# A change to a kernel

A Trainium2 kernel in raw Bass. Each change is traced through the code before it is run; then its result is given, and at the end why.

## The inputs

From the reference program:

~~~python
kernel_name = 'mk_flamingo_gated_d2_seqx_r2_f53e9f'
~~~

The reference program's inputs, by name, type and shape:

~~~text
x: float32 [8, 512, 512]
ctx_1024: float32 [8, 120, 512]
mask_BxS2_ik0: int32 [8, 120]
g_xattn: float32 [2]
g_ffn: float32 [2]
L0_xattn_W_q: float32 [512, 512]
L0_xattn_W_k: float32 [512, 512]
L0_xattn_W_v: float32 [512, 512]
L0_xattn_W_o: float32 [512, 512]
L0_ffn_Wc: float32 [512, 32, 4]
L0_ffn_bc: float32 [32, 4]
L0_ffn_W1: float32 [32, 4, 512, 32]
L0_ffn_b1: float32 [32, 4, 32]
L0_ffn_W2: float32 [32, 4, 512, 32]
L0_ffn_b2: float32 [32, 4, 512]
L1_xattn_Wq: float32 [512, 512]
L1_xattn_bq: float32 [512]
L1_xattn_Wk: float32 [512, 512]
L1_xattn_bk: float32 [512]
L1_xattn_Wv: float32 [512, 512]
L1_xattn_bv: float32 [512]
L1_xattn_Wo: float32 [512, 512]
L1_xattn_bo: float32 [512]
L1_ffn_W_r: float32 [512, 512]
L1_ffn_W_k: float32 [512, 512]
L1_ffn_W_v: float32 [512, 512]
L1_ffn_mu_r: float32 [512]
L1_ffn_mu_k: float32 [512]
~~~

## The kernel

This version passes the check below. Parts that the changes do not touch are left out, as marked.

~~~python
from collections import namedtuple
from contextlib import ExitStack
import concourse.bass as bass
import numpy as np
from concourse import mybir
ALU = mybir.AluOpType
ACT = mybir.ActivationFunctionType
AX = mybir.AxisListType
F32 = mybir.dt.float32
F32R = mybir.dt.float32r
I32 = mybir.dt.int32
P = 128
B, T, D = 8, 512, 512
S2 = 120
H, DK = 16, 32
C = D // P
NT = T // P
HJ = P // DK
ES, EF, G = 128, 32, 32
NG = B * T // G
GB = T // G
GT = P // G
NTILE = B * NT
# ... lines 24 to 30 left out
def f(ap):
    return ap.bitcast(F32)
EARLY_BYTES = 56800
KB = 1024
X_SPAN = 24 * KB + 32
# ... lines 36 to 45 left out
FFN_ROOMS = [("a1_wqh", (0, 16 * KB), "f_wh0 f_wl0"), ("a1_pr", (0, 16 * KB), "f_wh1 f_wl1"),
# ... lines 47 to 51 left out
             ("a1_pvs", (0, 4 * KB), "f_tmp"), ("e_b1", (0, 400), "f_mu f_gate f_stats f_mv f_mark f_ve f_rstd")]
HALF = B // 2
# ... lines 54 to 61 stand in the diff
Prepared = namedtuple("Prepared", "load_x load_weight load_constants high_parts low_parts tanh_gate power first_token "
                                  "mixes_low transposed mixes_high norm_first mixes_first transposes banks_back")
class Place:
    def __init__(self, nc, start, end):
        self.nc, self.here, self.end, self.at = nc, start, end, {}
    def __call__(self, name, shape, dt=F32):
        at = -(-self.here // 32) * 32
        self.here = at + 4 * int(np.prod(shape[1:]))
        assert self.here <= self.end, (name, self.here - self.end)
        self.at[name] = at
        return self.nc.alloc_sbuf_tensor_at(name, shape, dt, offset=at)
    def over(self, name, shape, other, dt=F32):
        return self.nc.alloc_sbuf_tensor_at(name, shape, dt, offset=self.at[other])
class Steps:
    def __init__(self, eng, sem, base=0):
        self.eng, self.sem, self.base, self.n = eng, sem, base, 0
# ... lines 78 to 80 left out
    def link(self, ins):
        self.count(ins)
        self.eng.wait_ge(self.sem, self.base + self.n)
# ... lines 84 to 97 left out
def three_passes(pe, out, lhs, rhs, ready=None):
    for c in range(C):
# ... lines 100 to 102 left out
        pe.matmul(out, ah, bh, start=(c == 0), stop=False)
# ... lines 104 to 110 stand in the diff
    w_hl = [(sb(f"kv_wh{i}", [P, C, D], F32R), sb(f"kv_wl{i}", [P, C, D], F32R)) for i in range(3)]
# ... lines 112 to 117 left out
    kh, kl = sb("kv_kh", [P, NK, HALF], F32R), sb("kv_kl", [P, NK, HALF], F32R)
    vo, bvm = sb("kv_vo", [S2, NV, D + 1]), sb("kv_bvm", [S2, 2, D])
    bk, bv = sb("kv_bk", [P, C]), sb("kv_bv", [S2, D])
# ... lines 121 to 128 stand in the diff
    w_in = [sem(f"kv_w_in{i}") for i in range(4)]
    hi_done, lo_done = sem("kv_hi_done"), sem("kv_lo_done")
    k_hi, k_lo, v_done = sem("kv_k_hi"), sem("kv_k_lo"), sem("kv_v_done")
# ... lines 132 to 139 stand in the diff
        units += [(1, "k", u), (1, "v", u - 2)]
    units += [(1, "v", 6), (1, "v", 7)]
    assert sorted(units) == [(lay, kind, u) for lay in range(2) for kind in "kv" for u in range(8)]
# ... lines 143 to 151 stand in the diff
    def stand_in(kind, u):
        return u - 1 if kind == "k" and u else 7 if kind == "v" and u == 5 else None
    def sync(sp):
        def load_w(i):
# ... lines 156 to 164 stand in the diff
            sp.wait_ge(k_lo, n + 1)
            sp.dma_start(kh_d[lay][rows, cols], f(kh[:, n % NK, :])).then_inc(k_st[n % NK], 16)
            sp.dma_start(kl_d[lay][rows, cols], f(kl[:, n % NK, :])).then_inc(k_st[n % NK], 16)
# ... lines 168 to 183 left out
        for n, (lay, kind, u) in enumerate(units):
# ... lines 185 to 190 left out
            elif not lay:
# ... lines 192 to 203 stand in the diff
            if n == 18:
# ... lines 205 to 211 stand in the diff
                following.load_output_weight(sp)
        for i in range(NK):
# ... lines 214 to 221 stand in the diff
        steps.link(pool.memset(vo[:, :, D:D + 1], 1.0))
# ... lines 223 to 232 stand in the diff
                pool.wait_ge(held_done, 1)
# ... lines 234 to 237 left out
                pool.tensor_tensor(kept[:, k], kraw[:, k], held[:, half * HALF:(half + 1) * HALF],
                                   ALU.mult).then_inc(kept_done, 1)
            j = norm_after(n)
# ... lines 241 to 246 stand in the diff
            for c in range(C):
                act.activation(wh[SLOT[i]][:, c], raw[SLOT[i]][:, c], ACT.Copy).then_inc(hi_done, 1)
# ... lines 249 to 257 left out
        for n, (lay, kind, u) in enumerate(units):
# ... lines 259 to 267 left out
            elif kind == "k":
                act.wait_ge(bias_in, 32)
                act.wait_ge(full[n % NB], n // NB + 1)
                if u >= NK:
# ... lines 272 to 294 stand in the diff
        def low_parts(hi, lo, whole, before):
            for c in range(C):
                dve.wait_ge(hi_done, before + c + 1)
                dve.tensor_tensor(lo[:, c], whole[:, c], f(hi[:, c]), ALU.subtract).then_inc(lo_done, 1)
# ... lines 299 to 323 left out
        def norm(j):
# ... lines 325 to 331 left out
            for t in range(NT):
                ins = dve.bn_aggr(mv[:, t, :], stats[:, t, :])
# ... lines 334 to 340 stand in the diff
        for n, (lay, kind, u) in enumerate(units):
# ... lines 342 to 347 left out
            if kind == "k" and not lay:
                dve.wait_ge(k_hi, u + 1)
                if u >= NK:
# ... lines 351 to 379 stand in the diff
            if n:
# ... lines 381 to 394 left out
            else:
                cols = slice(u * S2, (u + 1) * S2)
                last = three_passes(pe, bank[n % NB][0:S2, :],
# ... lines 398 to 405 stand in the diff
    return Engines(sync, gpsimd, scalar, vector, tensor), banks_read
# ... lines 407 to 409 left out
        self.before = {name: at for place in before for name, at in place.at.items()}
# ... lines 411 to 414 left out
        for of, (skip, size), names in self.rooms:
# ... lines 416 to 420 left out
    def over(self, name, shape, other, dt=F32):
        return self.nc.alloc_sbuf_tensor_at(name, shape, dt, offset=self.at[other])
class Uses:
    def __init__(self, before, turn, last, after=(), first=None):
        self.before, self.turn, self.last, self.after = before, turn, last, after
        self.first = turn if first is None else first
    def n(self, i, kind, k):
        known = i is None or isinstance(i, int)
        names = {None: self.before, 0: self.first, B - 1: self.last, B: self.after}.get(i, self.turn) \
            if known else self.turn
        at = [x for x, name in enumerate(names) if name == kind][k]
        if i is None:
            return at
        at += len(self.before)
        if known and i == 0:
            return at
# ... lines 437 to 451 stand in the diff
        V = Uses(["ln1"] + ["q"] * 2, ["pv"] * C + ["q"] * 2 + ["o"] * 2, ["pv"] * C + ["o"] * 2)
        W = Uses(["merge"] * 2 + ["ln1"] + ["q"] * 2, ["merge"] * 2 + ["q"] * 2 + ["o"] * 2, ["o"] * 2)
        TB = Uses(["merge"] * 2 + ["ln1"] + ["max"] * 8 + ["mt"], ["merge"] * 2 + ["mt"], [])
    M = Uses([] if route else ["ln1"] + ["max"] * 8, ["sum"], ["sum"])
    XS = 3 if merge else 2
    TQ = T // 4
    WV = (("w", W), ("v", V))
    TW = (("t", TB), ("w", W))
    MT = (("m", M), ("t", TB))
    FOUR = (*TW, ("v", V), ("m", M))
    n_ = lambda s: f"a{lay}_{s}"
    shapes = dict(
        wqh=([P, C, D], F32R), wql=([P, C, D], F32R), woh=([P, C, D], F32R), wol=([P, C, D], F32R),
        kl=([P, C, S2], F32R), mpick=([P, C, S2], F32R), kbd=([P, C, HJ * S2], F32R), vals=([S2, D + 1], F32),
        pick=([S2, C, C, DK], F32), bc=([P, C, C, P], F32R), mx=([P, NT, HJ, DK], F32), ident=([P, P], F32),
        mhalf=([P, NT], F32), gate=([P, 2], F32), part=([P, 1], F32), stats=([P, NT, 6], F32), mv=([P, NT, 2], F32),
# ... lines 468 to 474 stand in the diff
    small = "ident mhalf gate part stats mv mark ve rstd"
    tile = {}
    def allot(place, these):
        for n in these.split():
# ... lines 479 to 486 stand in the diff
    wqh, wql, woh, wol, kl, mpick, kbd, v, pick, bc, mx, ident, mhalf, gate, part, stats, mv, mark, ve, rstd, qh, ql, \
        xth, xtl, pr, ath, atl, pvs, mt, rs, rx, xn, xs = (tile[n] for n in (
# ... lines 489 to 491 left out
    if merge:
# ... lines 493 to 507 stand in the diff
    full, free = {k: sem(n_("full_" + k)) for k in names}, {k: sem(n_("free_" + k)) for k in names}
    x_in, x_st = sem(n_("x_in")), sem(n_("x_st"))
    k_in, kbd_in, v_in = sem(n_("k_in")), sem(n_("kbd_in")), sem(n_("v_in"))
# ... lines 511 to 513 left out
    const = sem(n_("const"))
    e_hi, e_lo, gated = sem(n_("e_hi")), sem(n_("e_lo")), sem(n_("gated"))
    ve_done, rstd_done = sem(n_("ve_done")), sem(n_("rstd_done"))
    xt_hi, q_hi, a_hi, a_lo = (sem(n_(s)) for s in ("xt_hi", "q_hi", "a_hi", "a_lo"))
# ... lines 518 to 524 stand in the diff
        bo_gated, bo_added, sums_done = sem(n_("bo_gated")), sem(n_("bo_added")), sem(n_("sums_done"))
        rp_in, permb_in = [sem(n_(f"rp_in{t}")) for t in range(NT)], sem(n_("permb_in"))
# ... lines 527 to 532 stand in the diff
        with eng.Fori(begin, B - last) as i:
            turn(i)
        for i in range(B - last, B):
            turn(i)
    rows = lambda w: w.rearrange("(c p) n -> p c n", p=P)
# ... lines 538 to 545 stand in the diff
# ... lines 546 to 552 left out
        of = 0 if isinstance(j, int) and j < HALF else 1
        src = io["rp"][of].rearrange("u (c j a t) s d -> (u c) s j t a d", c=2, a=GT, t=NT)
# ... lines 555 to 565 left out
    def load_weights(sp):
        load_query_weight(sp)
        sp.dma_start(raw_c[:, :, :], rows(io["wc"])).then_inc(w_in[2], 16)
        load_gates(sp)
        sp.dma_start(bcol[:, :], io["bc"].rearrange("(p a) -> p a", a=1)).then_inc(c_in, 16)
# ... lines 571 to 577 stand in the diff
        steps = Steps(pool, fchain, CONST_STEPS[n][0] if n in CONST_STEPS else 0)
# ... lines 579 to 620 left out
        steps = Steps(pool, fchain, CONST_STEPS[0][1] - 1)
# ... lines 622 to 650 left out
    def output_weights_high(act):
        act.wait_ge(w_in[1], 16)
        for c in range(C):
            act.activation(woh[:, c], raw_o[:, c], ACT.Copy).then_inc(w_hi[1], 1)
    def low_parts(eng, i):
        hi, lo, raw = ((wqh, wql, raw_q), (woh, wol, raw_o))[i]
# ... lines 657 to 693 stand in the diff
# ... lines 694 to 719 left out
    def stored(eng):
        eng.wait_ge(xn_st, 16 * B)
        eng.wait_ge(x_st, 16 * B)
        eng.wait_ge(perm_st, 16 * B)
# ... lines 724 to 732 stand in the diff
            load_output_weight(sp)
        def store_normed(i):
            sp.dma_start(tokens(io["xn_out"][i - 1]), xn[:, :, :]).then_inc(xn_st, 16)
# ... lines 736 to 741 left out
        def turn(i):
# ... lines 743 to 750 left out
            if merge and last:
# ... lines 752 to 760 left out
                sp.wait_ge(full["s3"], S.n(i, "bc", 0) + 1)
                after[0].load_weight(sp, 2)
            if tail:
# ... lines 764 to 772 stand in the diff
# ... lines 773 to 805 left out
        if route:
# ... lines 807 to 814 left out
            sp.wait_ge(perm_st, 16 * B)
        sp.wait_ge(x_st, 16 * B)
    def gpsimd(pool):
# ... lines 818 to 823 stand in the diff
            pool.tensor_tensor(rstd[:, :], ve[:, :], mhalf[:, :], ALU.pow).then_inc(rstd_done, 1)
# ... lines 825 to 841 left out
        def turn(i):
# ... lines 843 to 856 left out
# ... lines 857 to 862 stand in the diff
                after[0].mixes_low(pool, 0, 1)
# ... lines 864 to 874 stand in the diff
                act.activation(xth[:, c], bank[k][:, :], ACT.Copy).then_inc(xt_hi, 1)
# ... lines 876 to 896 left out
        if route:
            act.wait_ge(c_in, 16 * 4)
# ... lines 899 to 904 stand in the diff
# ... lines 905 to 911 left out
            def values(g):
                act.wait_ge(full["v"], V.n(i, "pv", g) + 1)
# ... lines 914 to 926 stand in the diff
# ... lines 927 to 939 left out
# ... lines 940 to 946 stand in the diff
# ... lines 947 to 960 left out
            if tail:
# ... lines 962 to 967 stand in the diff
# ... lines 968 to 970 left out
        def behind(act, p):
            if p == 20:
                act.wait_ge(front.cleared, 1)
            if p == 22:
                act.wait_ge(w_in[2], 16)
                act.activation(b2h[:, :], b2[:, :], ACT.Copy).then_inc(e_hi, 1)
                act.wait_ge(c_in, 16 * 3)
                act.activation(gate[:, :], gate[:, :], ACT.Tanh).then_inc(gated, 1)
# ... lines 979 to 992 stand in the diff
# ... lines 993 to 1002 left out
    def vector(dve, step_of=None):
        steps = Steps(dve, dchain)
# ... lines 1005 to 1023 left out
        def merged(steps, i, j, t):
# ... lines 1025 to 1029 left out
            dve.scalar_tensor_tensor(out=xt, in0=bank[k][:, :], scalar=gate[:, 1:2], in1=xt,
# ... lines 1031 to 1037 stand in the diff
                dve.tensor_tensor(xtl[:, c], bank[k][:, :], f(xth[:, c]), ALU.subtract)\
                   .then_inc(free[k], 1)
# ... lines 1040 to 1073 left out
        def behind(dve, p):
# ... lines 1075 to 1085 left out
            if p == MERGE_AT:
# ... lines 1087 to 1089 left out
                variance(steps, 0, ins)
# ... lines 1091 to 1097 stand in the diff
                maxima(None, MAXIMA_AT.index(p))
# ... lines 1099 to 1120 left out
        def turn(i):
            last, tail = last_turn(i), route and not first_turn(i)
# ... lines 1123 to 1134 stand in the diff
                for t in range(NT):
                    ins = merged(steps, i, j, t)
                variance(steps, j, ins)
                if first_turn(i):
# ... lines 1139 to 1145 stand in the diff
                after[0].norm_first(dve)
# ... lines 1147 to 1189 left out
        if route:
# ... lines 1191 to 1195 left out
                after[0].evict_dve(dve, 0, s, [a for a in range(4) if not after[0].on_act(s, a)])
# ... lines 1197 to 1210 stand in the diff
                last.then_inc(full[k], 1)
        def second_norm(i, cs):
            pe.wait_ge(normed, NT * i)
            for c in cs:
                k, uses = TW[c % 2]
                pe.wait_ge(free[k], uses.n(i, "ln2", c // 2))
                for t in range(NT):
                    last = pe.transpose(bank[k][:, t * P:(t + 1) * P], xn[:, t, c * P:(c + 1) * P],
                                        ident[:, :])
# ... lines 1220 to 1227 stand in the diff
        def queries(i, m):
# ... lines 1229 to 1335 left out
        def turn(i):
# ... lines 1337 to 1368 left out
                ins.then_inc(full[k], 1)
# ... lines 1370 to 1377 stand in the diff
                pe.wait_ge(free["t"], TB.n(B - 2, "mt", 0) + 1)
                pe.wait_ge(free["w"], W.n(B - 2, "o", 1) + 1)
                after[0].transposes(pe, None, (0, 1))
# ... lines 1381 to 1388 stand in the diff
# ... lines 1389 to 1460 left out
        for k, uses in WV:
            pe.wait_ge(free[k], uses.n(B - 1, "o", 1) + 1)
    if merge:
# ... lines 1464 to 1471 stand in the diff
# ... lines 1472 to 1480 left out
    chosen = sb["weights"]("e_chosen", [P, NTILE, ES])
# ... lines 1482 to 1489 left out
    x_in = [[sem(f"e_x_in{i}{q}") for q in range(4)] for i in range(2)]
# ... lines 1491 to 1517 left out
        sp.dma_start(chosen[:, tiles], io["chosen"][:, tiles]).then_inc(chosen_in[q], 16)
# ... lines 1519 to 1723 left out
    def turned(i, c):
        if i is None:
            return TURN_BANK[c % 2], c // 2
        return TURN_BANK[c], i + 2 if c < 2 else 3 * i + 1
# ... lines 1728 to 1732 left out
    mu, gate = tile("f_mu", [P, 2, C]), tile("f_gate", [P, 1])
    x4 = tile("f_x4", [P, 4, NT, D])
    xn = tile("f_xn", [P, NT, D])
    stats, mv = tile("f_stats", [P, NT, 6]), tile("f_mv", [P, NT, 2])
    mark = tile("f_mark", [P, 1])
    ve, rstd = tile("f_ve", [P, NT]), tile("f_rstd", [P, NT])
# ... lines 1739 to 1742 left out
    kh, kl = tile("f_kh", [P, C, T], F32R), tile("f_kl", [P, C, T], F32R)
    th, tmp = tile("f_th", [P, NT, D]), tile("f_tmp", [P, 2, D])
    bank = {k: eight[i] for k, i in BANK.items()}
    full, free = {k: sem(k + "_full") for k in BANK}, {k: sem(k + "_free") for k in BANK}
    w_in, c_in, x_in, x_st = [sem(f"f_w_in{i}") for i in range(3)], sem("f_c_in"), sem("f_x_in"), sem("f_x_st")
    w_hi, w_lo = [sem(f"f_w_hi{i}") for i in range(3)], [sem(f"f_w_lo{i}") for i in range(3)]
    const, gated = sem("f_const"), sem("f_gated")
    ve_done, rstd_done, xn_done = sem("f_ve_done"), sem("f_rstd_done"), sem("f_xn_done")
# ... lines 1751 to 1900 left out
        steps = Steps(dve, dchain, LN_STEPS + C)
# ... lines 1902 to 1962 left out
def build(nc, a, out):
    def dram(name, shape, dt=F32):
        return nc.dram_tensor(name, shape, dt).ap()
    N = B * S2
    kh_d = [dram(f"s_kh{i}", (D, N)) for i in range(2)]
# ... lines 1968 to 1978 stand in the diff
                  bq=a["bq"], bo=a["bo"], kh=kh_d[1], kl=kl_d[1], v=v_d[1], x_out=x3_d, perm=perm_d, rp=rp_d,
                  b2=a["b2"])
    third = dict(w=[a["wk"], a["wr"], a["wv"]], mu=[a["mu_k"], a["mu_r"]], gate=a["g_ffn"][1:2], x=x3_d, out=out)
    with ExitStack() as ctx:
        eight = [ctx.enter_context(nc.psum_tensor(f"b{i}", [P, 512], F32)) for i in range(8)]
        sem = Semaphores(nc)
        base, split, top = nc.sbuf_base, nc.sbuf_base + EARLY_BYTES, nc.sbuf_top
# ... lines 1986 to 1988 left out
        ex, begun, front = experts(nc, spaces, sem, eight, dict(
# ... lines 1990 to 1999 stand in the diff
        behind.append(prologue)
        last_tiles = Tiles(nc, [*spaces.values(), *tiles.places.values()], FFN_ROOMS)
        ffn, prepared = feed_forward(nc, last_tiles, sem, eight, ident, mhalf, third)
# ... lines 2003 to 2041 left out
def kernel(**inputs):
# ... lines 2043 to 2045 left out
    columns = lambda a: a.reshape(C, P).T
# ... lines 2047 to 2053 stand in the diff
        w1=by_use(g["L0_ffn_W1"]).transpose(1, 0, 2).reshape(D, ES * EF),
# ... lines 2055 to 2061 left out
        tie=np.linspace(0.0, 1e-6, G, dtype=np.float32),
# ... lines 2063 to 2071 left out
~~~

## The check

Each version is built for the chip and then run in the instruction-level simulator with its race detector on. The run must end, and the outputs must be finite and agree with the reference within bounds. A version can fail by a data race, a semaphore race, a deadlock, NaN or inf, wrong values, a read of memory that it has not written, or a refusal by the build. The simulator fills memory that was never written with NaN and refuses most reads of bytes that still belong to an earlier tile.

## Change 1, to the kernel above

~~~diff
--- before.py
+++ after.py
@@ -54,8 +54,8 @@
 Engines = namedtuple("Engines", "sync gpsimd scalar vector tensor")
 LN_STEPS = 4
 MERGE_AT, NORM_AT, QUERIES_AT, MAXIMA_AT, ROWS_AT = 39, 40, (42, 44, 47, 51), (45, 49, 53, 55), 57
-Ahead = namedtuple("Ahead", "load_weights load_first load_output_weight constants query_weights_high first_norm_high "
-                            "first_norm_low first_norm_turned")
+Ahead = namedtuple("Ahead", "load_weights load_first load_output_weight constants first_norm query_weights_high first_norm_high "
+                            "first_norm_low")
 Begun = namedtuple("Begun", "load_ahead gather evict_act evict_dve on_act chosen")
 Behind = namedtuple("Behind", "load act dve pe")
 Front = namedtuple("Front", "cleared half_written written groups_read spare_banks banks")
@@ -104,7 +104,7 @@
         pe.matmul(out, ah, bl, start=False, stop=False)
         last = pe.matmul(out, al, bh, start=False, stop=(c == C - 1))
     return last
-def keys_and_values(nc, sb, sem, bank, ctx_t, weights, biases, mask, mask_t, x, kh_d, kl_d, v_d, xn_d, following):
+def keys_and_values(nc, sb, sem, bank, ctx_t, weights, biases, mask, mask_t, x, kh_d, kl_d, v_d, norms_d, following):
     N = B * S2
     HALF = N // 2
     NB, NK, NV, NX = 4, 3, 4, 3
@@ -121,8 +121,7 @@
     mcol_i, vm = sb("kv_mcol_i", [S2, B], I32), sb("kv_vm", [S2, B])
     share, empty, mean = sb("kv_share", [P, B]), sb("kv_empty", [P, B]), sb("kv_mean", [P, 2, B // 2])
     stats, mv, mark = sb("kv_stats", [P, NT, 6]), sb("kv_mv", [P, NT, 2]), sb("kv_mark", [P, 1])
-    ve, less, mhalf = sb("kv_ve", [P, NT]), sb("kv_less", [P, NT]), sb("kv_mhalf", [P, NT])
-    rstd, shift = sb("kv_rstd", [P, 2, NT]), sb("kv_shift", [P, 2, NT])
+    ve, mhalf, norms = sb("kv_ve", [P, NT]), sb("kv_mhalf", [P, NT]), sb("kv_norms", [P, B, 2, NT])
     xb = sb("kv_xb", [P, NX, NT, D])
     full = [sem(f"kv_full{i}") for i in range(NB)]
     ctx_in, bias_in = [sem(f"kv_ctx_in{c}") for c in range(C)], sem("kv_bias_in")
@@ -132,8 +131,8 @@
     k_st, v_st = [sem(f"kv_k_st{i}") for i in range(NK)], [sem(f"kv_v_st{i}") for i in range(NV)]
     mask_in, held_done, vm_done = sem("kv_mask_in"), sem("kv_held_done"), sem("kv_vm_done")
     k_raw, kept_done, k_new, bvm_done = sem("kv_k_raw"), sem("kv_kept_done"), sem("kv_k_new"), sem("kv_bvm_done")
-    x_in, x_st = [sem(f"kv_x_in{i}") for i in range(NX)], [sem(f"kv_x_st{i}") for i in range(NX)]
-    const, ve_done, rstd_done, xn_done = (sem("kv_" + s) for s in ("const", "ve_done", "rstd_done", "xn_done"))
+    x_in, norm_st = [sem(f"kv_x_in{i}") for i in range(NX)], [sem(f"kv_norm_st{i}") for i in range(2)]
+    const, ve_done, rstd_done = (sem("kv_" + s) for s in ("const", "ve_done", "rstd_done"))
     chain, pchain = sem("kv_chain"), sem("kv_pchain")
     units = [(0, "k", u) for u in range(8)] + [(0, "v", u) for u in range(8)] + [(1, "k", 0), (1, "k", 1)]
     for u in range(2, 8):
@@ -143,9 +142,10 @@
     SLOT = (0, 1, 2, 0)
     SPLITS = {3: 1, 9: 2, 14: 3}
     MASKS, LAST_K = 12, len(units) - 4
+    NORMED, NORMED_HIGH, NORMED_LOW = {21: (0, 1), 23: (2, 3)}, {25: (0, 1), 27: (2, 3)}, {26: (0, 1), 28: (2, 3)}
     def norm_after(n):
         return n // 3 if n % 3 == 1 and n // 3 < B else None
-    def apply_after(n):
+    def stored_after(n):
         return n // 3 - 1 if n % 3 == 0 and 0 < n // 3 <= B else None
     def new_key(kind, u):
         return u - 2 if kind == "k" and u >= 2 else u + 1 if kind == "v" and u >= 5 and u <= 6 else None
@@ -156,9 +156,9 @@
             sp.dma_start(raw[SLOT[i]][:, :, :], weights[i].rearrange("(c p) n -> p c n", p=P)).then_inc(w_in[i], 16)
         def load_x(j):
             sp.dma_start(xb[:, j % NX], x[j].rearrange("(t p) d -> p t d", p=P)).then_inc(x_in[j % NX], 16)
-        def store_xn(j):
-            sp.wait_ge(xn_done, NT * (j + 1))
-            sp.dma_start(xn_d[j].rearrange("(t p) d -> p t d", p=P), xb[:, j % NX]).then_inc(x_st[j % NX], 16)
+        def store_norm(j):
+            sp.wait_ge(rstd_done, j + 1)
+            sp.dma_start(norms_d[j], norms[:, j]).then_inc(norm_st[j > 0], 16)
         def store_k(lay, u):
             n, m, half = 8 * lay + u, u // 2, u % 2
             rows, cols = slice(m * P, (m + 1) * P), slice(half * HALF, (half + 1) * HALF)
@@ -192,12 +192,12 @@
                 store_k(lay, u)
             if lay and new_key(kind, u) is not None:
                 store_k(lay, new_key(kind, u))
-            j = apply_after(n)
+            j = stored_after(n)
             if j is not None:
-                store_xn(j)
+                store_norm(j)
             elif n % 3 == 2 and NX <= n // 3 + 2 < B:
                 j = n // 3 + 2
-                sp.wait_ge(x_st[j % NX], 16 * (j // NX))
+                sp.wait_ge(ve_done, j - NX + 1)
                 load_x(j)
             if n == 13:
                 following.load_weights(sp)
@@ -205,7 +205,8 @@
                 for b in range(NK):
                     sp.wait_ge(k_st[b], 32 * len(range(b, 8, NK)))
                 sp.wait_ge(v_st[0], 16)
-                sp.wait_ge(x_st[0], 16)
+                sp.wait_ge(norm_st[0], 16)
+                sp.wait_ge(ve_done, B - 2)
                 following.load_first(sp)
             if n == LAST_K + 1:
                 sp.wait_ge(full[LAST_K % NB], LAST_K // NB + 1)
@@ -214,8 +215,7 @@
             sp.wait_ge(k_st[i], 32 * len(range(i, 16, NK)))
         for i in range(NV):
             sp.wait_ge(v_st[i], 16 * 16 // NV)
-        for i in range(NX):
-            sp.wait_ge(x_st[i], 16 * len(range(i, B, NX)))
+        sp.wait_ge(norm_st[1], 16 * (B - 1))
     def gpsimd(pool):
         steps = Steps(pool, pchain)
         pool.memset(mhalf[:, :], -0.5)
@@ -223,10 +223,7 @@
         pool.drain().then_inc(const, 1)
         def power(j):
             pool.wait_ge(ve_done, j + 1)
-            if j >= 2:
-                pool.wait_ge(xn_done, NT * (j - 1))
-            steps.link(pool.tensor_tensor(rstd[:, j % 2, :], ve[:, :], mhalf[:, :], ALU.pow))
-            pool.tensor_tensor(shift[:, j % 2, :], less[:, :], rstd[:, j % 2, :], ALU.mult).then_inc(rstd_done, 1)
+            pool.tensor_tensor(norms[:, j, 1, :], ve[:, :], mhalf[:, :], ALU.pow).then_inc(rstd_done, 1)
         for n, (lay, kind, u) in enumerate(units):
             if lay and kind == "k":
                 half, k = u % 2, u % NK
@@ -241,6 +238,8 @@
             if j is not None:
                 power(j)
             following.constants(pool, n)
+            if n in NORMED:
+                following.first_norm(pool, 0, NORMED[n])
     def scalar(act):
         def high_parts(i):
             act.wait_ge(w_in[i], 16)
@@ -272,23 +271,22 @@
                     act.wait_ge(kept_done, u - NK + 1)
                 act.activation(kraw[:, u % NK, :], bank[n % NB][:, 0:HALF], ACT.Identity,
                                bias=bk[:, u // 2:u // 2 + 1]).then_inc(k_raw, 1)
-            elif lay:
+            elif not lay:
+                k = u % NV
+                act.wait_ge(full[n % NB], n // NB + 1)
+                if u >= NV:
+                    act.wait_ge(v_st[k], 16 * (u // NV))
+                act.wait_ge(const, 1)
+                act.activation(vo[:, k, 0:D], bank[n % NB][0:S2, :], ACT.Copy).then_inc(v_done, 1)
+            else:
                 act.wait_ge(vm_done, 1)
                 if u >= 2:
                     act.wait_ge(v_done, 8 + u - 1)
                 act.activation(bvm[:, u % 2, :], bv[:, :], ACT.Copy, scale=vm[:, u:u + 1]).then_inc(bvm_done, 1)
             if lay and new_key(kind, u) is not None:
                 new_high(new_key(kind, u))
-            if n == len(units) - 1:
-                following.first_norm_high(act, 0)
-            j = apply_after(n)
-            if j is not None:
-                act.wait_ge(rstd_done, j + 1)
-                for t in range(NT):
-                    act.activation(xb[:, j % NX, t], xb[:, j % NX, t], ACT.Identity,
-                                   scale=rstd[:, j % 2, t:t + 1], bias=shift[:, j % 2, t:t + 1])\
-                       .then_inc(xn_done, 1)
-        following.first_norm_high(act, 1)
+            if n in NORMED_HIGH:
+                following.first_norm_high(act, 0, NORMED_HIGH[n])
     def vector(dve):
         steps = Steps(dve, chain)
         by_batch = lambda a: a.rearrange("p (b s) -> p b s", s=S2)
@@ -334,7 +332,7 @@
             steps.link(ins)
             if j:
                 dve.wait_ge(rstd_done, j)
-            dve.tensor_scalar(less[:, :], mv[:, :, 0], -1.0, None, ALU.mult)
+            dve.tensor_scalar(norms[:, j, 0, :], mv[:, :, 0], 1.0, None, ALU.mult)
             dve.tensor_scalar(ve[:, :], mv[:, :, 1], EPS, None, ALU.add).then_inc(ve_done, 1)
         low_parts(wh[0], wl[0], raw[0], 0)
         low_parts(ch, cl, craw, C)
@@ -351,29 +349,23 @@
                     dve.wait_ge(k_st[u % NK], 32 * (u // NK))
                 dve.tensor_tensor(kl[:, u % NK, :], src[:, 0:HALF], f(kh[:, u % NK, :]), ALU.subtract)\
                    .then_inc(k_lo, 1)
-            elif kind == "v":
-                k = (8 * lay + u) % NV
+            elif kind == "v" and lay:
+                k = (8 + u) % NV
                 dve.wait_ge(full[n % NB], n // NB + 1)
-                if lay or u >= NV:
-                    dve.wait_ge(v_st[k], 16 * ((8 * lay + u) // NV))
-                if lay:
-                    dve.wait_ge(bvm_done, u + 1)
-                    dve.tensor_scalar(vo[:, k, D:D + 1], vm[:, u:u + 1], 1.0, None, ALU.mult)
-                    dve.scalar_tensor_tensor(out=vo[:, k, 0:D], in0=src[0:S2, :], scalar=vm[:, u:u + 1],
-                                             in1=bvm[:, u % 2, :], op0=ALU.mult, op1=ALU.add).then_inc(v_done, 1)
-                else:
-                    dve.wait_ge(const, 1)
-                    dve.tensor_copy(vo[:, k, 0:D], src[0:S2, :]).then_inc(v_done, 1)
+                dve.wait_ge(v_st[k], 16 * ((8 + u) // NV))
+                dve.wait_ge(bvm_done, u + 1)
+                dve.tensor_scalar(vo[:, k, D:D + 1], vm[:, u:u + 1], 1.0, None, ALU.mult)
+                dve.scalar_tensor_tensor(out=vo[:, k, 0:D], in0=src[0:S2, :], scalar=vm[:, u:u + 1],
+                                         in1=bvm[:, u % 2, :], op0=ALU.mult, op1=ALU.add).then_inc(v_done, 1)
             if lay and new_key(kind, u) is not None:
                 new_low(new_key(kind, u))
             if lay and stand_in(kind, u) is not None:
                 stand_ins(stand_in(kind, u))
-            if n == len(units) - 1:
-                following.first_norm_low(dve, 0)
+            if n in NORMED_LOW:
+                following.first_norm_low(dve, 0, NORMED_LOW[n])
             j = norm_after(n)
             if j is not None:
                 norm(j)
-        following.first_norm_low(dve, 1)
     def tensor(pe):
         for n, (lay, kind, u) in enumerate(units):
             i = 2 * lay + (kind == "v")
@@ -398,8 +390,6 @@
                                     lambda c: (ch[:, c, cols], cl[:, c, cols]),
                                     lambda c: (wh[s][:, c, :], wl[s][:, c, :]))
             last.then_inc(full[n % NB], 1)
-            if n >= len(units) - 2:
-                following.first_norm_turned(pe, n - len(units) + 2)
     def banks_read(pe):
         pe.wait_ge(v_done, 16)
         pe.wait_ge(k_raw, 8)
@@ -437,15 +427,15 @@
         if known and i == B:
             return at + len(self.first) + len(self.turn) * (B - 2) + len(self.last)
         return i * len(self.turn) + (at + len(self.first) - len(self.turn))
-def attention(nc, lay, io, early, late, sem, eight, after, front=None):
+def attention(nc, lay, io, early, late, sem, eight, after, front=None, turned_place=None):
     route, merge = lay == 0, lay == 1
     if route:
         S = Uses(["max"] * C + ["score"], ["score"] * 3 + ["bc"] + ["max"] * C + ["score"], ["score"] * 3 + ["bc"])
         V = Uses(["q"] * 2, ["pv"] * C + ["q"] * 2 + ["o"] * 2, ["pv"] * C + ["o"] * 2)
-        W = Uses(["ln1"] * 2 + ["q"] * 2, ["ln1"] * 2 + ["ln2"] * 2 + ["q"] * 2 + ["o"] * 2, ["ln2"] * 2 + ["o"] * 2,
-                 ["ln2"] * 2, ["ln1"] * 2 + ["q"] * 2 + ["o"] * 2)
-        TB = Uses(["ln1"] * 2 + ["mt"], ["ln1"] * 2 + ["ln2"] * 2 + ["logits", "chosen", "mt"],
-                  ["ln2"] * 2 + ["logits", "chosen"], ["ln2"] * 2 + ["logits", "chosen"], ["ln1"] * 2 + ["mt"])
+        W = Uses(["q"] * 2, ["ln2"] * 2 + ["q"] * 2 + ["o"] * 2, ["ln2"] * 2 + ["o"] * 2, ["ln2"] * 2,
+                 ["q"] * 2 + ["o"] * 2)
+        TB = Uses(["mt"], ["ln2"] * 2 + ["logits", "chosen", "mt"], ["ln2"] * 2 + ["logits", "chosen"],
+                  ["ln2"] * 2 + ["logits", "chosen"], ["mt"])
     else:
         S = Uses(["score"], ["score"] * 3 + ["ln1", "bc"] + ["max"] * C + ["score"],
                  ["score"] * 3 + ["bc"])
@@ -468,7 +458,7 @@
         mark=([P, NT + 1], F32), ve=([P, NT], F32), rstd=([P, NT], F32), qh=([P, C, T], F32R), ql=([P, C, T], F32R),
         xth=([P, C, T], F32R), xtl=([P, C, T], F32R), pr=([S2, RING, T], F32), ath=([P, C, T], F32R),
         atl=([P, C, T], F32R), pvs=([P, C, T], F32), mt=([P, T], F32R), rs=([P, TQ], F32), rx=([P, TQ], F32R),
-        xn=([P, NT, D], F32), x=([P, XS, NT, D] if route else [P, XS, X_SPAN // 4], F32), xn1=([P, NT, D], F32), wch=([P, C, ES], F32R),
+        xn=([P, NT, D], F32), x=([P, XS, NT, D] if route else [P, XS, X_SPAN // 4], F32), xr=([P, C, T], F32), mr=([P, 2 * T], F32), wch=([P, C, ES], F32R),
         wcl=([P, C, ES], F32R), bcol=([P, 1], F32), tie=([P, G], F32), lg=([P, T], F32), gmax=([P, GB], F32),
         perm=([P, T], F32), chosen=([P, NT, ES], F32), bq=([P, C], F32), bo=([P, D], F32), b2h=([ES, D], F32R),
         b2l=([ES, D], F32R), rp=([ES, NT, GT, D], F32), permb=([ES, T], F32R), sums=([S2, C, C, DK], F32))
@@ -479,8 +469,9 @@
             shape, dt = shapes[n]
             tile[n] = place(n_(n), shape, dt)
     if route:
-        allot(early, "wqh wql kl mpick kbd vals pick bc mx xn1 wch wcl bcol tie " + small)
+        allot(early, "wqh wql kl mpick kbd vals pick bc mx xr wch wcl bcol tie " + small)
         allot(late, "qh ql xth xtl woh wol pr ath atl pvs mt rs rx lg gmax perm chosen xn x")
+        allot(turned_place, "mr")
     else:
         allot(early, "wqh wql xth xtl rp xn permb b2h b2l bo x qh ql pvs woh wol pr ath atl kbd kl mpick vals pick bc mx "
                      "mt rs rx sums bq " + small)
@@ -493,15 +484,14 @@
         xs = xs[:, :, 0:NT * D].rearrange("p x (t d) -> p x t d", d=D)
     place_of = lambda j: j % XS if route else (j + 2) % XS
     if route:
-        xn1, wch, wcl, bcol, tie, lg, gmax, perm, chosen = (tile[n] for n in (
-            "xn1 wch wcl bcol tie lg gmax perm chosen").split())
+        xr, mr, wch, wcl, bcol, tie, lg, gmax, perm, chosen = (tile[n] for n in (
+            "xr mr wch wcl bcol tie lg gmax perm chosen").split())
         raw_c = early.over(n_("raw_c"), [P, C, ES], n_("wcl"))
         sums = pick
     else:
-        xn1 = xn
         bq, bo, b2h, b2l, rp, permb, sums = (tile[n] for n in "bq bo b2h b2l rp permb sums".split())
         b2 = early.over(n_("b2"), [ES, D], n_("b2l"))
-    blank = xn1[:, :, :] if route else late.over(n_("blank"), [P, C, C * P], n_("bc"))
+    blank = xr[:, :, :] if route else late.over(n_("blank"), [P, C, C * P], n_("bc"))
     xn_0 = None if route else late.over(n_("xn_0"), [P, NT, D], n_("ql"))
     names = ("s0", "s1", "s2", "s3", "v", "w", "t", "m")
     bank = dict(zip(names, eight))
@@ -518,7 +508,8 @@
     dchain, fchain = sem(n_("dchain")), sem(n_("fchain"))
     normed, step = sem(n_("normed")), sem(n_("step"))
     if route:
-        xn1_in, xn_st, perm_st, chosen_st = (sem(n_(s)) for s in ("xn1_in", "xn_st", "perm_st", "chosen_st"))
+        xr_in, xn_st, perm_st, chosen_st = (sem(n_(s)) for s in ("xr_in", "xn_st", "perm_st", "chosen_st"))
+        centred, scaled, xt_lo = sem(n_("centred")), sem(n_("scaled")), sem(n_("xt_lo"))
         permed, yt_hi = sem(n_("permed")), sem(n_("yt_hi"))
     else:
         bo_in = sem(n_("bo_in"))
@@ -527,6 +518,7 @@
     last_turn = lambda i: isinstance(i, int) and i == B - 1
     first_turn = lambda i: isinstance(i, int) and i == 0
     prior = lambda i: None if first_turn(i) else i - 1
+    two_ahead = lambda i: not isinstance(i, int) or i < B - 2
     def turns(eng, turn, last=1, begin=2 if route else 1):
         for i in range(begin):
             turn(i)
@@ -538,8 +530,9 @@
     tokens = lambda a: a.rearrange("(t p) d -> p t d", p=P)
     def load_x(sp, j):
         sp.dma_start(xs[:, place_of(j)], tokens(io["x"][j])).then_inc(x_in, 16)
-    def load_normed(sp, j):
-        sp.dma_start(xn1[:, :, :], tokens(io["xn_in"][j])).then_inc(xn1_in, 16)
+    def load_turned(sp, j):
+        sp.dma_start(xr[:, :, :], rows(io["x_t"][j])).then_inc(xr_in, 16)
+        sp.dma_start(mr[:, :], io["norms"][j].rearrange("p a t -> (p a t)").partition_broadcast(P)).then_inc(xr_in, 16)
     def load_keys(sp, j):
         cols = bass.ds(j * S2, S2)
         src = io["kh"].rearrange("(c j p) s -> j p c s", p=DK, j=HJ)
@@ -571,7 +564,7 @@
         sp.dma_start(tie[:, :], io["tie"].partition_broadcast(P)).then_inc(c_in, 16)
     def load_first(sp):
         sp.wait_ge(const, 4)
-        load_normed(sp, 0)
+        load_turned(sp, 0)
         load_keys(sp, 0)
         load_v(sp, 0)
     def constants(pool, n):
@@ -657,37 +650,33 @@
         for c in range(C):
             eng.wait_ge(w_hi[i], c + 1)
             eng.tensor_tensor(lo[:, c], raw[:, c], f(hi[:, c]), ALU.subtract).then_inc(w_lo[i], 1)
-    def first_norm_turned(pe, i):
-        pe.wait_ge(const, 4)
-        pe.wait_ge(xn1_in, 16)
-        for c in (2 * i, 2 * i + 1):
-            k, uses = TW[c % 2]
-            pe.wait_ge(free[k], uses.n(None, "ln1", c // 2))
-            for t in range(NT):
-                last = pe.transpose(bank[k][:, t * P:(t + 1) * P], xn1[:, t, c * P:(c + 1) * P], ident[:, :])
-            last.then_inc(full[k], 1)
-    def first_norm_high(act, i):
-        for c in (2 * i, 2 * i + 1):
-            k, uses = TW[c % 2]
-            act.wait_ge(full[k], uses.n(None, "ln1", c // 2) + 1)
-            act.activation(xth[:, c], bank[k][:, :], ACT.Copy).then_inc(xt_hi, 1)
-    def first_norm_low(dve, i):
-        for c in (2 * i, 2 * i + 1):
-            k = TW[c % 2][0]
-            dve.wait_ge(xt_hi, c + 1)
-            dve.tensor_tensor(xtl[:, c], bank[k][:, :], f(xth[:, c]), ALU.subtract).then_inc(free[k], 1)
+    def first_norm(pool, j, cs):
+        by_token = mr[:, :].rearrange("q (p a t) -> q a t p", a=2, t=NT)
+        mean, rstd_ = by_token[:, 0], by_token[:, 1]
+        of = lambda c: xr[:, c].rearrange("q (t p) -> q t p", p=P)
+        for c in cs:
+            pool.wait_ge(xr_in, 32 * (j + 1))
+            pool.tensor_tensor(of(c), of(c), mean, ALU.subtract).then_inc(centred, 1)
+        for c in cs:
+            pool.wait_ge(centred, C * j + c + 1)
+            pool.tensor_tensor(of(c), of(c), rstd_, ALU.mult).then_inc(scaled, 1)
+    def first_norm_high(act, j, cs=range(C)):
+        for c in cs:
+            act.wait_ge(scaled, C * j + c + 1)
+            act.activation(xth[:, c], xr[:, c], ACT.Copy).then_inc(xt_hi, 1)
+    def first_norm_low(dve, j, cs=range(C)):
+        for c in cs:
+            dve.wait_ge(xt_hi, C * j + c + 1)
+            dve.tensor_tensor(xtl[:, c], xr[:, c], f(xth[:, c]), ALU.subtract).then_inc(xt_lo, 1)
     def max_bank(i, r, t):
         if merge and i is None:
             k, uses = MT[t % 2]
             return k, uses.n(None, "max", 2 * r + t // 2)
         return f"s{t}", S.n(i, "max", r)
     def turned(i, c):
-        if merge and i is not None:
+        if i is not None:
             return f"s{c}", S.n(i, "ln1", 0)
-        if merge:
-            return FOUR[c][0], FOUR[c][1].n(None, "ln1", 0)
-        k, uses = TW[c % 2]
-        return k, uses.n(i, "ln1", c // 2)
+        return FOUR[c][0], FOUR[c][1].n(None, "ln1", 0)
     def load_behind(sp, u):
         if u == 6:
             sp.wait_ge(front.cleared, 1)
@@ -724,9 +713,8 @@
     def sync(sp):
         if route:
             load_x(sp, 0)
-            for k, uses in TW:
-                sp.wait_ge(full[k], uses.n(None, "ln1", 1) + 1)
-            load_normed(sp, 1)
+            sp.wait_ge(xt_lo, C)
+            load_turned(sp, 1)
         else:
             for q in range(4):
                 front.written(sp, q)
@@ -764,9 +752,8 @@
                 sp.wait_ge(normed, NT * i)
                 store_normed(i)
             if route and ahead:
-                for k, uses in TW:
-                    sp.wait_ge(full[k], uses.n(i, "ln1", 1) + 1)
-                load_normed(sp, i + 2)
+                sp.wait_ge(xt_lo, C * (i + 2))
+                load_turned(sp, i + 2)
             if merge and ahead:
                 for k, uses in TW:
                     sp.wait_ge(full[k], uses.n(i, "merge", 1) + 1)
@@ -818,6 +805,7 @@
         if merge:
             constants(pool, 0)
         else:
+            first_norm(pool, 1, range(C))
             low_parts(pool, 1)
         def power(count):
             pool.wait_ge(ve_done, count + 1)
@@ -857,6 +845,8 @@
             for g in range(C):
                 pool.wait_ge(a_hi, C * i + g + 1)
                 pool.tensor_tensor(atl[:, g], pvs[:, g], f(ath[:, g]), ALU.subtract).then_inc(a_lo, 1)
+            if route and two_ahead(i):
+                first_norm(pool, i + 2, range(C))
             if merge and last:
                 after[0].low_parts(pool, 0)
                 after[0].low_parts(pool, 1)
@@ -864,11 +854,11 @@
             if merge and not last:
                 pool.wait_ge(full["m"], M.n(i, "sum", 0) + 1)
                 weigh_sums(i + 1)
-        turns(pool, turn)
+        turns(pool, turn, 2 if route else 1)
         if route:
             power(B - 1)
     def scalar(act, step_of=None):
-        def first_norm(i, cs):
+        def turned_high(i, cs):
             for c in cs:
                 k, use = turned(i, c)
                 act.wait_ge(full[k], use + 1)
@@ -899,6 +889,7 @@
             act.activation(gate[:, :], gate[:, :], ACT.Tanh).then_inc(gated, 1)
             queries(None, range(C))
             output_weights_high(act)
+            first_norm_high(act, 1)
             negated_max(None)
         def turn(i):
             last, tail = last_turn(i), route and not first_turn(i)
@@ -914,13 +905,9 @@
                 act.activation(pvs[:, g], bank["v"][:, :], ACT.Copy).then_inc(free["v"], 1)
             for h in range(0, 4):
                 exp(h)
-            if route and not last:
-                first_norm(i, (0, 1))
             for h in range(4, 8):
                 exp(h)
             values(0)
-            if route and not last:
-                first_norm(i, (2, 3))
             if merge and last:
                 after[0].transposed(act, None, (0, 1))
             for h in range(8, 12):
@@ -940,7 +927,7 @@
             if merge and first_turn(i):
                 output_weights_high(act)
             if merge and not last:
-                first_norm(i, range(C))
+                turned_high(i, range(C))
             if merge and last:
                 after[0].mixes_high(act, 0, 0, (2, 3))
             values(3)
@@ -962,6 +949,8 @@
                 choices_out(i)
             if not last:
                 queries(i, (3,))
+                if route and two_ahead(i):
+                    first_norm_high(act, i + 2)
                 negated_max(i)
             if merge and last:
                 after[0].tanh_gate(act)
@@ -979,14 +968,14 @@
             if p == MERGE_AT:
                 query_weights_high(act)
             if p == NORM_AT:
-                first_norm(None, range(C))
+                turned_high(None, range(C))
             if p in QUERIES_AT:
                 queries(None, (QUERIES_AT.index(p),))
             if p == ROWS_AT:
                 negated_max(None)
         if step_of is not None:
             return behind(act, step_of)
-        turns(act, turn)
+        turns(act, turn, 2 if route else 1)
         if route:
             every = range(4)
             after[0].evict_act(act, 0, 0, every)
@@ -1031,7 +1020,7 @@
                                      op0=ALU.mult, op1=ALU.add).then_inc(free[k], 1)
             dve.wait_ge(free[k], uses.n(i, "merge", t // 2) + 1)
             return statistics(steps, xs[:, place_of(j)], t)
-        def first_norm(i, j, cs):
+        def turned_low(i, j, cs):
             for c in cs:
                 k, _ = turned(i, c)
                 dve.wait_ge(xt_hi, C * j + c + 1)
@@ -1091,7 +1080,7 @@
                 apply(xs[:, place_of(0)], 0, xn_0)
                 low_parts(dve, 0)
             if p == NORM_AT:
-                first_norm(None, 0, range(C))
+                turned_low(None, 0, range(C))
             if p in QUERIES_AT:
                 queries(0, (QUERIES_AT.index(p),))
             if p in MAXIMA_AT:
@@ -1123,12 +1112,10 @@
             steps = Steps(dve, dchain, BEFORE if first_turn(i) else BEFORE + FIRST + TURN * (i - 1))
             j = i + 1
             if route:
-                if not last:
-                    first_norm(i, j, (0, 1))
                 if tail:
                     apply(xs[:, place_of(i - 1)], i - 1)
                 if not last:
-                    first_norm(i, j, (2, 3))
+                    first_norm_low(dve, j)
                 if tail:
                     second_norm(i, range(C))
             elif not last:
@@ -1139,7 +1126,7 @@
                     for q in (2, 3):
                         front.written(dve, q)
                 apply(xs[:, place_of(j)], j)
-                first_norm(i, j, range(C))
+                turned_low(i, j, range(C))
             else:
                 dve.wait_ge(x_st, 16 * (B - 1))
                 dve.wait_ge(bo_added, NT * B)
@@ -1197,14 +1184,11 @@
             stored(dve)
     def tensor(pe, banks_read=None, step_of=None):
         def first_norm(i, cs):
-            if merge:
-                pe.wait_ge(normed, NT * (1 if i is None else i + 2))
-            else:
-                pe.wait_ge(xn1_in, 16 * (1 if i is None else i + 2))
+            pe.wait_ge(normed, NT * (1 if i is None else i + 2))
             for c in cs:
                 k, use = turned(i, c)
                 pe.wait_ge(free[k], use)
-                src = xn_0 if merge and i is None else xn1
+                src = xn_0 if i is None else xn
                 for t in range(NT):
                     last = pe.transpose(bank[k][:, t * P:(t + 1) * P], src[:, t, c * P:(c + 1) * P],
                                         ident[:, :])
@@ -1220,8 +1204,11 @@
                 last.then_inc(full[k], 1)
         def first_ready(i):
             def ready(c):
-                k, use = turned(i, c)
-                pe.wait_ge(free[k], use + 1)
+                if route:
+                    pe.wait_ge(xt_lo, C * (0 if i is None else i + 1) + c + 1)
+                else:
+                    k, use = turned(i, c)
+                    pe.wait_ge(free[k], use + 1)
             return ready
         def second_ready(i):
             return lambda c: pe.wait_ge(free[TW[c % 2][0]], TW[c % 2][1].n(i, "ln2", c // 2) + 1)
@@ -1370,8 +1357,6 @@
             if merging:
                 merge_tile(i, i + 1, 0)
                 merge_tile(i, i + 1, 1)
-            elif route and not last_:
-                first_norm(i, (0, 1))
             scores(i, i, 1)
             values(0)
             if merge and last_:
@@ -1381,8 +1366,6 @@
             if merging:
                 merge_tile(i, i + 1, 2)
                 merge_tile(i, i + 1, 3)
-            elif route and not last_:
-                first_norm(i, (2, 3))
             scores(i, i, 2)
             values(1)
             if merge and last_:
@@ -1464,8 +1447,8 @@
         return Engines(sync, gpsimd, scalar, vector, tensor), banks_free, ident, mhalf, \
             Behind(load_behind, lambda act, k: scalar(act, k), lambda dve, k: vector(dve, k),
                    lambda pe, k: tensor(pe, None, k))
-    ahead = Ahead(load_weights, load_first, load_output_weight, constants, query_weights_high, first_norm_high,
-              first_norm_low, first_norm_turned)
+    ahead = Ahead(load_weights, load_first, load_output_weight, constants, first_norm, query_weights_high,
+                  first_norm_high, first_norm_low)
     return Engines(sync, gpsimd, scalar, vector, tensor), ahead
 def experts(nc, sb, sem, eight, io, behind):
     XQ = NTILE // 4
@@ -1968,11 +1951,11 @@
     kl_d = [dram(f"s_kl{i}", (D, N)) for i in range(2)]
     v_d = [dram(f"s_v{i}", (N, D + 1)) for i in range(2)]
     x1_d, x3_d, xn_d = dram("s_x1", (B, T, D)), dram("s_x3", (B, T, D)), dram("s_xn", (B, T, D))
-    xn0_d = dram("s_xn0", (B, T, D))
+    norms_d = dram("s_norms", (B, P, 2, NT))
     perm_d = dram("s_perm", (ES, B * T))
     chosen_d = dram("s_chosen", (P, NTILE, ES))
     rp_d = [dram(f"s_rp{i}", (EK // 2, P, EJ, D)) for i in range(2)]
-    first = dict(x=a["x"], xn_in=xn0_d, wq=a["q0"], wo=a["o0"], gate=a["g_xattn"][0:1],
+    first = dict(x=a["x"], x_t=a["x_t"], norms=norms_d, wq=a["q0"], wo=a["o0"], gate=a["g_xattn"][0:1],
                  gate_before=a["g_ffn"][0:1], wc=a["wc"], bc=a["bc"], tie=a["tie"], kh=kh_d[0], kl=kl_d[0],
                  v=v_d[0], x_out=x1_d, xn_out=xn_d, perm=perm_d, chosen=chosen_d)
     second = dict(x=x1_d, wq=a["q1"], wo=a["o1"], gate=a["g_xattn"][1:2], gate_before=a["g_ffn"][0:1],
@@ -1990,10 +1973,11 @@
             chosen=chosen_d, xn=xn_d.rearrange("b (t p) d -> (b t) p d", p=P), w1=a["w1"], b1=a["b1"], w2=a["w2"],
             rp=rp_d), behind)
         mine = len(sem.held)
-        l0, ahead = attention(nc, 0, first, Place(nc, base, split), Place(nc, split, top), sem, eight, [begun])
+        l0, ahead = attention(nc, 0, first, Place(nc, base, split), Place(nc, split, top), sem, eight, [begun],
+                              turned_place=Place(nc, top - 8 * KB, top - 4 * KB + 32))
         kv, banks_read = keys_and_values(nc, Place(nc, split, top), sem, eight, a["ctx_t"],
                                          [a["k0"], a["v0"], a["k1"], a["v1"]], [a["bk"], a["bv"]], a["mask"],
-                                         a["mask_t"], a["x"], kh_d, kl_d, v_d, xn0_d, ahead)
+                                         a["mask_t"], a["x"], kh_d, kl_d, v_d, norms_d, ahead)
         numbers = sem.passed(mine, len(sem.held))
         tiles = Tiles(nc, spaces.values(), SECOND_ROOMS)
         l1, banks_free, ident, mhalf, prologue = attention(nc, 1, second, tiles, tiles, sem, eight, later, front)
@@ -2047,7 +2031,7 @@
     by_use = lambda a: a.reshape(EK // 2, 2, 2, 2, *a.shape[2:]).transpose(0, 2, 3, 1, *range(4, a.ndim + 2))\
         .reshape(ES, *a.shape[2:])
     arrays = dict(
-        x=g["x"], ctx_t=g["ctx_1024"].reshape(B * S2, D).T, mask=g["mask_BxS2_ik0"], mask_t=g["mask_BxS2_ik0"].T,
+        x=g["x"], x_t=g["x"].transpose(0, 2, 1), ctx_t=g["ctx_1024"].reshape(B * S2, D).T, mask=g["mask_BxS2_ik0"], mask_t=g["mask_BxS2_ik0"].T,
         g_xattn=g["g_xattn"], g_ffn=g["g_ffn"],
         q0=g["L0_xattn_W_q"].T, k0=g["L0_xattn_W_k"].T, v0=g["L0_xattn_W_v"].T, o0=g["L0_xattn_W_o"].T,
         wc=g["L0_ffn_Wc"].reshape(D, ES), bc=g["L0_ffn_bc"].reshape(ES),
~~~

### Trace

1. Inventory, in diff order.
 - `Ahead` gains `first_norm` and loses `first_norm_turned`.
 - kv tiles: `less`, `rstd`, `shift` give way to `norms` [P, 8, 2, 4].
 - kv semaphores: `x_st` becomes `norm_st` (two); `xn_done` goes.
 - `store_norm` replaces `store_xn`; `load_x` now waits on `ve_done`. `load_first` is gated by `norm_st[0]` and `ve_done` 6.
 - Pool `power` writes `norms[:, j, 1]`; pool, ACT and DVE call the first norm at units 21/23, 25/27, 26/28.
 - Layer 0 V eviction moves from DVE to ACT.
 - Attention: `ln1` leaves W and TB; `xn1` becomes `xr`; `mr` (4 KiB) sits at `top - 8 KB`. New semaphores: `xr_in`, `centred`, `scaled`, `xt_lo`.
 - Pool and ACT peel two turns; PE ln1 transposes go; inputs gain `x_t`.

2. Unit order. Units 16 to 31 are k0 k1 k2 v0 k3 v1 k4 v2 k5 v3 k6 v4 k7 v5 v6 v7. `norm(j)` runs at n = 3j+1: 1, 4, ..., 16 (j=5), 19, 22. `stored_after` gives j=0 at n=3, j=5 at n=18, j=7 at n=24.

3. Is a stored norm complete? DVE writes `norms[:, j, 0, :]`, then `ve` with `ve_done`. Pool waits `ve_done` j+1, writes the other half and increments `rstd_done`. Sync waits `rstd_done` j+1. The Trainium skill's PSUM page gives VectorE a strict FIFO queue, so the mean precedes the increment of the later instruction. `ve` reuse is held by `dve.wait_ge(rstd_done, j)`. Each j owns its columns of `norms`, so no store reads bytes that are later rewritten.

4. `xb` reuse. At n=14, j=6 waits `ve_done` 4, which is norm(3), the last reader of slot 0. At n=17, j=7 waits 5, norm(4), slot 1. Nothing writes `xb` otherwise now, so waiting on its reader is enough.

5. Does `mr` collide with kv tiles while kv runs? `xb` is the last SBUF tile printed, and slot 2 is its last 8 KiB. With the place ending at `top`, slot 2 cannot start above `top - 8 KB`, so `mr` lies in slot 2 or beyond `xb`. Slot 2 last holds j=5, read by norm(5). `sp.wait_ge(ve_done, B - 2)` is 6, exactly norm(5) finished. Its own place spans 4 KiB plus 32 bytes of rounding for 2·512·4 = 4096 bytes. Closed for kv.

6. Does `mr` collide with late tiles of layer 0? Without `pr`, late sums to about 105 KiB; `pr` is `RING` times 2 KiB, and `RING` is in left-out lines. At 16 it is about 137 KiB against roughly 152 KiB, leaving the top 8 KiB clear. The printed lines do not settle it. The kv growth is 160 bytes, and that total cannot be formed either.

7. DRAM order. `load_first` reads `norms_d[0]` after `norm_st[0]` 16, whose only increment is j=0 (`norm_st[j > 0]`). `load_turned(1)` follows kv's closing wait `norm_st[1]` 16·7. Two loads share `xr_in`; pool waits for 32·(j+1), the full sum, and the next pair is issued only after `xt_lo`. No partial count is trusted.

8. Layout. `norms_d[j]` is (P, 2, NT), flattened with index p·8 + a·4 + t. `by_token` views `mr` as q a t p, so `mean[q, t, p]` is token t·128+p. `xr[q, c, n]` is x[n, c·128+q] from `x_t`. Subtracting the mean and then multiplying by rstd is the normalisation. All operands are SBUF F32 of at most three dims, legal on GpSimd.

9. Do early writes to `xth` and `xtl` hit live kv tiles? Late order is qh, ql, xth, xtl, at 8 KiB each, so xth is 16–24 KiB from `split`. The kv place begins with `w_hl`: wh0, wl0, wh1, wl1, so xth lies on `kv_wh1` and xtl on `kv_wl1`. `SLOT = (0, 1, 2, 0)` uses slot 1 only for units 8 to 15. At n=25 ACT has already waited for `full` of unit 24, so PE is past unit 15. DVE writes after `xt_hi`, which inherits that. Any tile laid over these by left-out lines cannot be judged.

10. kv liveness. Sync n=18 needs `rstd_done` 6 (pool n=16), `ve_done` 6 (DVE n=16) and `const` 4. Pool n=21 waits `xr_in` 32, then goes on; n=22 gives power(7). ACT n=25 needs `scaled` 2 (pool 21), n=27 needs 4 (pool 23); DVE 26 and 28 need `xt_hi` 2 and 4. No edge points backwards, if the constants finish before unit 21; their schedule is left out.

11. `v_done` now has two incrementers. ACT makes 1 to 8; DVE makes 9 to 16. Can DVE's first come early? At n=19 it waits `bvm_done` 1, made by ACT behind all eight layer 0 copies. The skill's strict FIFO for ScalarE orders them, so no mixed count arises. `vo` slots are reused behind `v_st` 16·((8+u)//4), and ACT waits `const` for the ones column.

12. Lost waits. PE used to wait `const` before using `ident`. Its queries now wait `xt_lo` ≥ 1, which follows `xt_hi`, `scaled`, `xr_in` and sync's `sp.wait_ge(const, 4)`. The identity is still ordered.

13. Attention reuse of `xr`, `xth`, `xtl`. Start: ACT does `queries(None, range(C))`, so PE has read both j=0 tiles, then `first_norm_high(act, 1)`. DVE's `first_norm_low(dve, 1)` waits `xt_hi` 5. In turn 2, ACT writes j=4 after `queries(i, (3,))`, meaning queries of j=3 are complete; PE had waited `xt_lo` 16. Sync loads j=4 after `xt_lo` 16, the end of j=3. All three tiles close on those counts. The second norm cannot share xth, since the old order was ln1, ln2, q.

14. Last trips. Pool and ACT loop i = 2..5, then 6 and 7 as ints. `two_ahead(5)` reaches j=7; `two_ahead(6)` is false. DVE's low part at i=6 is j=7, `xt_hi` 29 to 32, made by ACT in turn 5. Counts match.

15. Turn cycle. ACT at the end of turn i needs pool's `first_norm(i+2)`, after `a_hi` 4i+4 from earlier in that ACT turn. Pool needs sync's load, which needs DVE's low part at the turn's start. DVE's `apply` now precedes that low part and needs `rstd_done` of i-1. No cycle.

16. Bank counts. W before is two q; TB before is one mt. The producing transposes and their ACT and DVE consumers all vanish together, and `first_ready` no longer asks for `free`. `FOUR` in `turned` serves merge alone.

17. Weighing. No printed line fails. The riskiest new access is the `mr` load over `xb` slot 2, closed by `sp.wait_ge(ve_done, B - 2)`. What remains is space and overlap in unseen lines. The forecast is a pass.

Verdict before the run: it passes the check (chance of passing: 77 in 100).

### Result

The version passed the check. It also gave the right result on a Trainium2 chip.

## Why change 1 passed

A near version failed with a data race:

~~~text
RaceCondition: Single-core race (core 0)
WRITE(a0_mr_99) without proper synchronization with prior op READ(kv_bv_126) which is Activation instruction #41, but this WRITE is only synchronized with Activation instructions through #40. The current op is SDMA packets on HWDGE queue of SP (qSPDynamicHW) engines 0,1,2,3,4,5,6,7,8,9,10,11,12,13,14,15 (#59 on engine 0).
Prior Instruction I-2165 : ACT Activation wait:S[kv_vm_done]>=1 out=[dt.float32@kv_bvm_124_set:[[1024, 120], [1, 512]]] in=[dt.float32@kv_bv_126_set:[[512, 120], [1, 512]], 0, dt.float32@kv_vm_128_set:[[8, 120], [1, 1]], 0] func=ActivationFunctionType.Copy  update:S[kv_bvm_done]++1
[cut]
~~~

From that version to this one:

~~~diff
--- before.py
+++ after.py
@@ -207,4 +207,5 @@
                 sp.wait_ge(v_st[0], 16)
                 sp.wait_ge(norm_st[0], 16)
+                sp.wait_ge(ve_done, B - 2)
                 following.load_first(sp)
             if n == LAST_K + 1:
@@ -427,5 +428,5 @@
             return at + len(self.first) + len(self.turn) * (B - 2) + len(self.last)
         return i * len(self.turn) + (at + len(self.first) - len(self.turn))
-def attention(nc, lay, io, early, late, sem, eight, after, front=None):
+def attention(nc, lay, io, early, late, sem, eight, after, front=None, turned_place=None):
     route, merge = lay == 0, lay == 1
     if route:
@@ -470,5 +471,6 @@
     if route:
         allot(early, "wqh wql kl mpick kbd vals pick bc mx xr wch wcl bcol tie " + small)
-        allot(late, "qh ql xth xtl woh wol pr ath atl pvs mt rs rx lg gmax perm chosen xn x mr")
+        allot(late, "qh ql xth xtl woh wol pr ath atl pvs mt rs rx lg gmax perm chosen xn x")
+        allot(turned_place, "mr")
     else:
         allot(early, "wqh wql xth xtl rp xn permb b2h b2l bo x qh ql pvs woh wol pr ath atl kbd kl mpick vals pick bc mx "
@@ -1972,5 +1974,6 @@
             rp=rp_d), behind)
         mine = len(sem.held)
-        l0, ahead = attention(nc, 0, first, Place(nc, base, split), Place(nc, split, top), sem, eight, [begun])
+        l0, ahead = attention(nc, 0, first, Place(nc, base, split), Place(nc, split, top), sem, eight, [begun],
+                              turned_place=Place(nc, top - 8 * KB, top - 4 * KB + 32))
         kv, banks_read = keys_and_values(nc, Place(nc, split, top), sem, eight, a["ctx_t"],
                                          [a["k0"], a["v0"], a["k1"], a["v1"]], [a["bk"], a["bv"]], a["mask"],
~~~

The early load of `mr` could most easily have broken. `load_first` runs in sync's unit 18 while keys-and-values tiles are still live, and `load_turned` writes 4096 bytes per partition of `mr`.

In the near version `mr` was the last name allotted in `late`. The message shows that write landing on `kv_bv_126`, still read by the ACT activation that fills `bvm` (#41), with the write ordered only through #40. Those `bvm` activations belong to layer-1 `v` units; sync waits for none of them before the load.

Here `mr` stands in `Place(nc, top - 8 * KB, top - 4 * KB + 32)`. `xb` is the last printed keys-and-values tile, and its slot 2 is its final 8 KiB, so the slot cannot start above `top - 8 * KB`. `mr` therefore touches only slot 2 or space beyond it. Slot 2 holds j = 2 and then j = 5, whose last reader is `norm(5)`. `sp.wait_ge(ve_done, B - 2)` waits for 6, the increment at the end of `norm(5)`. In the same unit `store_norm(5)` already waits `rstd_done` 6, which Pool raises only after `ve_done` 6, so the new placement is what cures the race and the wait states the order directly.

The rule, from the message, is that a DMA's write must be synchronized with every prior read of the same bytes by a compute engine.

The trace in hindsight. The forecast was right. Step 5 decided it: slot 2, j = 5, `ve_done` 6. Recounted: `mr` 4096 bytes; late tiles about 105 KiB without `pr`; `xt_lo` 16 before j = 4 is loaded in turn 2; `xt_hi` 29 to 32 for j = 7.

Step 6 tried 16 for `RING`, a value left out, and said that the printed lines do not settle the space. Steps 9 and 10 left open further overlays and when the constants finish; step 15's account of what `apply` waits for rests on a body not printed. The result settles that the build found the space, that no race or deadlock arose in the simulator, and that the chip run was right; it does not confirm the value of `RING`.

To carry over. When a load is issued early into space shared with a phase still running, find which of that phase's tiles lie under the destination and check that the issuing queue waits for the last reader of each, on whichever engine it runs.
